# First feed-forward block: the two-trip rolled loops of the vector, gpsimd, scalar and tensor engines unrolled in Python, with the look-ahead stages bounded by the pair count

A Trainium2 kernel in raw Bass, reviewed for correctness before it was run.

## The reference

~~~python
import numpy as np
import jax
import jax.numpy as jnp
def _softmax(x, axis=-1):
    return jax.nn.softmax(x, axis=axis)
def _gelu(x):
    return jax.nn.gelu(x, approximate=True)
def _silu(x):
    return jax.nn.silu(x)
def _sigmoid(x):
    return jax.nn.sigmoid(x)
def _layernorm(x, axis=-1, eps=1e-05):
    m = jnp.mean(x, axis=axis, keepdims=True)
    v = jnp.var(x, axis=axis, keepdims=True)
    return (x - m) / jnp.sqrt(v + eps)
def _scatter_add(tgt, idx, src, axis=0):
    return tgt.at[idx].add(src)
def _segment_sum(src, seg, n):
    return jax.ops.segment_sum(src, seg, n)
kernel_name = 'mk_flamingo_gated_d2_seqx_r8_b98d10'
def setup_inputs(seed: int=0):
    np.random.seed(seed)
    _w = jnp.asarray
    def _rec_inputs():
        import jax
        import jax.numpy as jnp
        _rk = jax.random.key(seed)
        x = -0.0002928 + 1 * jax.random.normal(jax.random.fold_in(_rk, 1), (32, 128, 128), jnp.float32)
        _lenS = 128 - jax.random.randint(jax.random.fold_in(_rk, 7), (32,), 0, max(1, 128 // 4) + 1, jnp.int32)
        _lenS2 = 128 - jax.random.randint(jax.random.fold_in(_rk, 8), (32,), 0, max(1, 128 // 4) + 1, jnp.int32)
        _ctx_1024P = jax.random.normal(jax.random.fold_in(_rk, 11), (32, 16, 128), jnp.float32)
        _ctx_1024c = jax.random.dirichlet(jax.random.fold_in(_rk, 511), 0.3 * jnp.ones((16,), jnp.float32), (32, 128))
        _ctx_1024t = jnp.einsum('bsk,bkd->bsd', _ctx_1024c, _ctx_1024P)
        _ctx_1024t = _ctx_1024t * jax.lax.rsqrt(jnp.mean(jnp.square(_ctx_1024t)) + 1e-12) * 0.953939
        ctx_1024 = -1.39393e-06 + 0.999914 * (_ctx_1024t + 0.3 * jax.random.normal(jax.random.fold_in(_rk, 611), (32, 128, 128), jnp.float32))
        _g = jax.random.normal(jax.random.fold_in(_rk, 9001), (2, 2), jnp.float32)
        _g = jnp.sign(_g) * jnp.maximum(jnp.abs(_g), 1.0) + (_g == 0) * 1.0
        g_xattn = _g[0]
        g_ffn = _g[1]
        return (x, ctx_1024, g_xattn, g_ffn)
    x, ctx_1024, g_xattn, g_ffn = _rec_inputs()
    def _L0_xattn_setup():
        import jax, jax.numpy as jnp
        import numpy as np
        D_MODEL = 128
        NUM_HEADS = 16
        HEAD_DIM = D_MODEL // NUM_HEADS
        key = jax.random.key(seed)
        ks = jax.random.split(key, 11)
        B, S, D = (2, 256, D_MODEL)
        s = 1.0 / np.sqrt(D)
        inp = {'query': jax.random.normal(ks[0], (B, S, D), jnp.float32), 'key': jax.random.normal(ks[1], (B, S, D), jnp.float32), 'value': jax.random.normal(ks[2], (B, S, D), jnp.float32), 'Wq': jax.random.normal(ks[3], (D, D), jnp.float32) * s, 'bq': jnp.zeros((D,), jnp.float32), 'Wk': jax.random.normal(ks[4], (D, D), jnp.float32) * s, 'bk': jnp.zeros((D,), jnp.float32), 'Wv': jax.random.normal(ks[5], (D, D), jnp.float32) * s, 'bv': jnp.zeros((D,), jnp.float32), 'Wo': jax.random.normal(ks[6], (D, D), jnp.float32) * s, 'bo': jnp.zeros((D,), jnp.float32)}
        return inp
    _L0_xattn_all = _L0_xattn_setup()
    _L0_xattn_in = {k: v for k, v in _L0_xattn_all.items() if k in ('Wq', 'bq', 'Wk', 'bk', 'Wv', 'bv', 'Wo', 'bo')}
    del _L0_xattn_all
    def _L0_ffn_setup():
        import jax, jax.numpy as jnp
        import numpy as np
        MICRO_BATCHES = 2
        TOP_K = 2
        NUM_EXPERTS = 8
        B, S, D = (4, 512, 128)
        H = 4 * D
        key = jax.random.key(seed)
        ks = jax.random.split(key, 8)
        s = 0.02
        return {'x': jax.random.normal(ks[0], (B, S, D), jnp.float32), 'ln_scale': jnp.ones((D,), jnp.float32), 'ln_bias': jnp.zeros((D,), jnp.float32), 'attn_w': jax.random.normal(ks[1], (D, D), jnp.float32) * s, 'attn_b': jnp.zeros((D,), jnp.float32), 'gate_w': jax.random.normal(ks[2], (NUM_EXPERTS, D), jnp.float32) * s, 'w1': jax.random.normal(ks[3], (NUM_EXPERTS, D, H), jnp.float32) * s, 'b1': jnp.zeros((NUM_EXPERTS, H), jnp.float32), 'w2': jax.random.normal(ks[4], (NUM_EXPERTS, H, D), jnp.float32) * s, 'b2': jnp.zeros((NUM_EXPERTS, D), jnp.float32), 'next_w': jax.random.normal(ks[5], (D, D), jnp.float32) * s, 'next_b': jnp.zeros((D,), jnp.float32)}
    _L0_ffn_all = _L0_ffn_setup()
    _L0_ffn_in = {k: v for k, v in _L0_ffn_all.items() if k in ('ln_scale', 'ln_bias', 'attn_w', 'attn_b', 'gate_w', 'w1', 'b1', 'w2', 'b2', 'next_w', 'next_b')}
    del _L0_ffn_all
    def _L1_xattn_setup():
        import jax, jax.numpy as jnp
        import numpy as np
        B, N, D_MODEL, H, DH = (2, 256, 128, 16, 64)
        SCALE = DH ** (-0.5)
        key = jax.random.key(seed)
        ks = jax.random.split(key, 6)
        def lin(k, fan_in, shape):
            return jax.random.normal(k, shape, dtype=jnp.float32) / np.sqrt(fan_in)
        return {'x': jax.random.normal(ks[0], (B, N, D_MODEL), dtype=jnp.float32), 'context': jax.random.normal(ks[1], (B, N, D_MODEL), dtype=jnp.float32), 'Wq': lin(ks[2], D_MODEL, (D_MODEL, H * DH)), 'Wk': lin(ks[3], D_MODEL, (D_MODEL, H * DH)), 'Wv': lin(ks[4], D_MODEL, (D_MODEL, H * DH)), 'Wo': lin(ks[5], H * DH, (H * DH, D_MODEL)), 'bo': jnp.zeros((D_MODEL,), dtype=jnp.float32)}
    _L1_xattn_all = _L1_xattn_setup()
    _L1_xattn_in = {k: v for k, v in _L1_xattn_all.items() if k in ('Wq', 'Wk', 'Wv', 'Wo', 'bo')}
    del _L1_xattn_all
    def _L1_ffn_setup():
        import jax, jax.numpy as jnp
        import numpy as np
        S, B, H, I, E = (64, 2, 128, 352, 8)
        key = jax.random.key(seed)
        ks = jax.random.split(key, 5)
        return {'hidden_states': jax.random.normal(ks[0], (S, B, H), dtype=jnp.float32), 'router_w': jax.random.normal(ks[1], (E, H), dtype=jnp.float32) * 0.02, 'gate_w': jax.random.normal(ks[2], (E, I, H), dtype=jnp.float32) * 0.02, 'up_w': jax.random.normal(ks[3], (E, I, H), dtype=jnp.float32) * 0.02, 'down_w': jax.random.normal(ks[4], (E, H, I), dtype=jnp.float32) * 0.02}
    _L1_ffn_all = _L1_ffn_setup()
    _L1_ffn_in = {k: v for k, v in _L1_ffn_all.items() if k in ('router_w', 'gate_w', 'up_w', 'down_w')}
    del _L1_ffn_all
    return {'x': x, 'ctx_1024': ctx_1024, 'g_xattn': g_xattn, 'g_ffn': g_ffn, 'L0_xattn_Wq': _L0_xattn_in['Wq'], 'L0_xattn_bq': _L0_xattn_in['bq'], 'L0_xattn_Wk': _L0_xattn_in['Wk'], 'L0_xattn_bk': _L0_xattn_in['bk'], 'L0_xattn_Wv': _L0_xattn_in['Wv'], 'L0_xattn_bv': _L0_xattn_in['bv'], 'L0_xattn_Wo': _L0_xattn_in['Wo'], 'L0_xattn_bo': _L0_xattn_in['bo'], 'L0_ffn_ln_scale': _L0_ffn_in['ln_scale'], 'L0_ffn_ln_bias': _L0_ffn_in['ln_bias'], 'L0_ffn_attn_w': _L0_ffn_in['attn_w'], 'L0_ffn_attn_b': _L0_ffn_in['attn_b'], 'L0_ffn_gate_w': _L0_ffn_in['gate_w'], 'L0_ffn_w1': _L0_ffn_in['w1'], 'L0_ffn_b1': _L0_ffn_in['b1'], 'L0_ffn_w2': _L0_ffn_in['w2'], 'L0_ffn_b2': _L0_ffn_in['b2'], 'L0_ffn_next_w': _L0_ffn_in['next_w'], 'L0_ffn_next_b': _L0_ffn_in['next_b'], 'L1_xattn_Wq': _L1_xattn_in['Wq'], 'L1_xattn_Wk': _L1_xattn_in['Wk'], 'L1_xattn_Wv': _L1_xattn_in['Wv'], 'L1_xattn_Wo': _L1_xattn_in['Wo'], 'L1_xattn_bo': _L1_xattn_in['bo'], 'L1_ffn_router_w': _L1_ffn_in['router_w'], 'L1_ffn_gate_w': _L1_ffn_in['gate_w'], 'L1_ffn_up_w': _L1_ffn_in['up_w'], 'L1_ffn_down_w': _L1_ffn_in['down_w']}
def reference(x, ctx_1024, g_xattn, g_ffn, L0_xattn_Wq, L0_xattn_bq, L0_xattn_Wk, L0_xattn_bk, L0_xattn_Wv, L0_xattn_bv, L0_xattn_Wo, L0_xattn_bo, L0_ffn_ln_scale, L0_ffn_ln_bias, L0_ffn_attn_w, L0_ffn_attn_b, L0_ffn_gate_w, L0_ffn_w1, L0_ffn_b1, L0_ffn_w2, L0_ffn_b2, L0_ffn_next_w, L0_ffn_next_b, L1_xattn_Wq, L1_xattn_Wk, L1_xattn_Wv, L1_xattn_Wo, L1_xattn_bo, L1_ffn_router_w, L1_ffn_gate_w, L1_ffn_up_w, L1_ffn_down_w):
    import jax
    import jax.numpy as jnp
    def _L0_xattn_ref(query, key, value, Wq, bq, Wk, bk, Wv, bv, Wo, bo):
        import jax, jax.numpy as jnp
        import numpy as np
        D_MODEL = 128
        NUM_HEADS = 16
        HEAD_DIM = D_MODEL // NUM_HEADS
        B, S, D = query.shape
        H, Hd = (NUM_HEADS, HEAD_DIM)
        Q = (query @ Wq.T + bq).reshape(B, S, H, Hd).transpose(0, 2, 1, 3)
        K = (key @ Wk.T + bk).reshape(B, S, H, Hd).transpose(0, 2, 1, 3)
        V = (value @ Wv.T + bv).reshape(B, S, H, Hd).transpose(0, 2, 1, 3)
        scale = 1.0 / jnp.sqrt(jnp.asarray(Hd, Q.dtype))
        scores = jnp.einsum('bhqd,bhkd->bhqk', Q, K) * scale
        attn = jax.nn.softmax(scores, axis=-1)
        out = jnp.einsum('bhqk,bhkd->bhqd', attn, V)
        out = out.transpose(0, 2, 1, 3).reshape(B, S, D)
        return out @ Wo.T + bo
    def _L0_ffn_ref(x, ln_scale, ln_bias, attn_w, attn_b, gate_w, w1, b1, w2, b2, next_w, next_b):
        import jax, jax.numpy as jnp
        import numpy as np
        MICRO_BATCHES = 2
        TOP_K = 2
        NUM_EXPERTS = 8
        B, S, D = (4, 512, 128)
        H = 4 * D
        b, s, d = x.shape
        flat = x.reshape(b * s, d)
        mu = jnp.mean(flat, axis=-1, keepdims=True)
        var = jnp.mean((flat - mu) ** 2, axis=-1, keepdims=True)
        xn = (flat - mu) * jax.lax.rsqrt(var + 1e-05) * ln_scale + ln_bias
        x_attn = xn @ attn_w.T + attn_b + flat
        logits = x_attn @ gate_w.T
        _vals, _idx = jax.lax.top_k(logits, TOP_K)
        e = w1.shape[0]
        n = b * s // (MICRO_BATCHES * e)
        xe = x_attn.reshape(MICRO_BATCHES, e, n, d)
        h = jax.nn.gelu(jnp.einsum('mend,edh->menh', xe, w1) + b1[None, :, None, :], approximate=False)
        eo = jnp.einsum('menh,ehd->mend', h, w2) + b2[None, :, None, :]
        eo = eo.reshape(b * s, d)
        out = jax.nn.gelu(eo @ next_w.T + next_b, approximate=False)
        return out.reshape(b, s, d)
    def _L1_xattn_ref(x, context, Wq, Wk, Wv, Wo, bo):
        import jax, jax.numpy as jnp
        import numpy as np
        B, N, D_MODEL, H, DH = (2, 256, 128, 16, 64)
        SCALE = DH ** (-0.5)
        b, n, _ = x.shape
        m = context.shape[1]
        q = (x @ Wq).reshape(b, n, H, DH)
        k = (context @ Wk * SCALE).reshape(b, m, H, DH)
        v = (context @ Wv).reshape(b, m, H, DH)
        scores = jnp.einsum('bihd,bjhd->bhij', q, k)
        attn = jax.nn.softmax(scores, axis=-1)
        out = jnp.einsum('bhij,bjhd->bihd', attn, v)
        out = out.reshape(b, n, H * DH)
        return out @ Wo + bo
    def _L1_ffn_ref(hidden_states, router_w, gate_w, up_w, down_w):
        import jax, jax.numpy as jnp
        import numpy as np
        S, B, H, I, E = (64, 2, 128, 352, 8)
        router_logits = jnp.einsum('sbh,eh->sbe', hidden_states, router_w)
        routing_indices = jnp.argmax(router_logits, axis=-1)
        out = jnp.zeros_like(hidden_states)
        for e in range(E):
            mask = (routing_indices == e)[..., None]
            xe = jnp.where(mask, hidden_states, 0.0)
            g = jnp.einsum('sbh,ih->sbi', xe, gate_w[e])
            u = jnp.einsum('sbh,ih->sbi', xe, up_w[e])
            ye = jnp.einsum('sbi,hi->sbh', jax.nn.silu(g) * u, down_w[e])
            out = out + jnp.where(mask, ye, 0.0)
        return out
    x = x + jnp.tanh(g_xattn[0]) * _L0_xattn_ref(_layernorm(x, axis=-1), ctx_1024, ctx_1024, L0_xattn_Wq, L0_xattn_bq, L0_xattn_Wk, L0_xattn_bk, L0_xattn_Wv, L0_xattn_bv, L0_xattn_Wo, L0_xattn_bo)
    x = x + jnp.tanh(g_ffn[0]) * _L0_ffn_ref(_layernorm(x, axis=-1), L0_ffn_ln_scale, L0_ffn_ln_bias, L0_ffn_attn_w, L0_ffn_attn_b, L0_ffn_gate_w, L0_ffn_w1, L0_ffn_b1, L0_ffn_w2, L0_ffn_b2, L0_ffn_next_w, L0_ffn_next_b)
    x = x + jnp.tanh(g_xattn[1]) * _L1_xattn_ref(_layernorm(x, axis=-1), ctx_1024, L1_xattn_Wq, L1_xattn_Wk, L1_xattn_Wv, L1_xattn_Wo, L1_xattn_bo)
    x = x + jnp.tanh(g_ffn[1]) * _L1_ffn_ref(_layernorm(x, axis=-1), L1_ffn_router_w, L1_ffn_gate_w, L1_ffn_up_w, L1_ffn_down_w)
    return x
_drawn_inputs = setup_inputs
def setup_inputs(seed=0):
    import zlib
    import numpy as np
    out = dict(_drawn_inputs(seed))
    spreads = {'g_ffn': (-1.0, 0.6),
     'L0_xattn_bq': (0.0, 0.509),
     'L0_xattn_bk': (0.0, 0.8),
     'L0_xattn_bv': (0.0, 0.1),
     'L0_xattn_bo': (0.0, 0.1),
     'L0_ffn_ln_scale': (1.0, 0.6),
     'L0_ffn_ln_bias': (0.0, 0.8),
     'L0_ffn_attn_b': (0.0, 0.8),
     'L0_ffn_b1': (0.0, 0.8),
     'L0_ffn_b2': (0.0, 0.8),
     'L0_ffn_next_b': (0.0, 0.1),
     'L1_xattn_bo': (0.0, 0.1)}
    factors = {'L0_ffn_attn_w': 8.0,
     'L0_ffn_w1': 8.0,
     'L0_ffn_w2': 8.0,
     'L0_ffn_next_w': 6.797,
     'L1_ffn_router_w': 8.0,
     'L1_ffn_gate_w': 8.0,
     'L1_ffn_up_w': 8.0,
     'L1_ffn_down_w': 8.0}
    for name, (base, spread) in spreads.items():
        noise = np.random.default_rng([zlib.crc32(name.encode()), seed]).standard_normal(out[name].shape)
        drawn = base * np.exp(spread * noise) if base else spread * noise
        out[name] = jnp.asarray(drawn.astype(out[name].dtype))
    for name, factor in factors.items():
        out[name] = (out[name] * factor).astype(out[name].dtype)
    return out
~~~

## The kernel before

This version passed the check below.

Parts that the change does not touch are left out, as marked.

~~~python
from contextlib import ExitStack
import numpy as np
import concourse.bass as bass
from concourse import mybir
ALU = mybir.AluOpType
ACT = mybir.ActivationFunctionType
F32 = mybir.dt.float32
F16 = mybir.dt.float16
BF16 = mybir.dt.bfloat16
I32 = mybir.dt.int32
AX = mybir.AxisListType
P = 128
B = 32
PAIRS = B // 2
H = 16
D0 = P // H
G = 32
HD1 = 64
E = 8
H0 = 4
I1 = 352
CHUNKS = ((0, 128), (128, 128), (256, 96))
EPS = 1e-5
TILES = B + E - 1
AHEAD = 8
TILES_STEP = 3
EARLY_STEPS = 4
EARLY = EARLY_STEPS * TILES_STEP
EARLY_PAIRS = 10
LEFT = TILES - EARLY
LISTED = TILES + 2 * TILES_STEP
REGION = B * P + P
CONSTS = 4 + 3 * E + TILES_STEP
WARM_UP = 8
SPLIT = 2 * E * I1 + 2 * H * HD1
SPLIT_FROM, SPLIT_TO = 8, 28
SPLIT_STEP = SPLIT // (SPLIT_TO - SPLIT_FROM)
ROW = P + 4
DEVIATION, SHIFT, TOKEN = P, P + 1, P + 3
# ... lines 40 to 47 left out
def prepare(nc, ctx, normed, raw, A, k):
    def sb(name, shape, dt=F32):
        return ctx.enter_context(nc.sbuf_tensor(name, shape, dt))
# ... lines 51 to 85 left out
    k.expert_rows = nc.dram_tensor("expert_rows", (E * REGION + (LISTED - B) * P, ROW), F32, kind="Internal").ap()
    k.rows_cleared = ctx.enter_context(nc.semaphore("rows_cleared"))
    k.x_landed = ctx.enter_context(nc.semaphore("x_landed"))
    k.more_landed = ctx.enter_context(nc.semaphore("more_landed"))
    k.g_landed = ctx.enter_context(nc.semaphore("g_landed"))
    k.router_landed = ctx.enter_context(nc.semaphore("router_landed"))
    k.router, k.router_c = (k.downT[0:E, 2, n, :] for n in (4, 5))
    k.router_bn = k.downT[0:E, 2, 6, 0:8]
    k.bias_landed = ctx.enter_context(nc.semaphore("bias_landed"))
    k.picks_ready = ctx.enter_context(nc.semaphore("picks_ready"))
    k.ffn0_landed = ctx.enter_context(nc.semaphore("ffn0_landed"))
    k.norms = Norms(nc, normed, k)
    k.pick_strip = k.norms.shared[:, 1, 1].rearrange("p u n -> p (u n)").bitcast(BF16).rearrange("p (j n) -> p j n", j=4)
    k.w_raw = raw.enter_context(nc.sbuf_tensor("w_raw", [P, SPLIT], F32))
    k.wvT = raw.enter_context(nc.sbuf_tensor("wvT", [P, H // 2, P], F32))
    k.wo1 = raw.enter_context(nc.sbuf_tensor("wo1", [P, H // 2, P], F32))
    k.norms.xn = k.w_raw[:, 0:8 * P].rearrange("p (w s u n) -> p w s u n", w=2, s=2, u=2)
    k.late_landed = ctx.enter_context(nc.semaphore("late_landed"))
    k.folded = ctx.enter_context(nc.semaphore("folded"))
    k.M_hi_ready = ctx.enter_context(nc.semaphore("M_hi_ready"))
    k.M_lo_ready = ctx.enter_context(nc.semaphore("M_lo_ready"))
    k.split_landed = ctx.enter_context(nc.semaphore("split_landed"))
    k.early_landed = ctx.enter_context(nc.semaphore("early_landed"))
    k.rows_landed = [ctx.enter_context(nc.semaphore("rows_landed_" + name)) for name in ("even", "odd")]
    k.down_landed = ctx.enter_context(nc.semaphore("down_landed"))
    with ExitStack() as tmp:
        def tb(name, shape, dt=F32):
            return tmp.enter_context(nc.sbuf_tensor(name, shape, dt))
        def sem(name):
            return tmp.enter_context(nc.semaphore(name))
# ... lines 116 to 118 left out
        warm_bank = tmp.enter_context(nc.psum_tensor("setup_bank", [P, 512], F32))
        names = "small_landed zeroed const_ready split_hi numbered selected".split()
        small_landed, zeroed, const_ready, split_hi, numbered, selected = map(sem, names)
        with nc.Block() as block:
            @block.sync
            def _(sp):
# ... lines 125 to 130 left out
            def _(pool):
                nc.gpsimd.memset(k.ident[:, :], 0.0).then_inc(const_ready, 1)
                nc.gpsimd.iota(numbers[:, :], pattern=[[P, B]], base=0, channel_multiplier=1).then_inc(numbered, 1)
                pool.wait_ge(const_ready, 1)
                nc.gpsimd.affine_select(out=k.ident[:, :], in_=k.ident[:, :], compare_op=ALU.not_equal, fill=1.0,
                                        base=0, pattern=[[-1, P]], channel_multiplier=1).then_inc(const_ready, 1)
                pool.wait_ge(const_ready, 2)
# ... lines 138 to 154 left out
            def _(dve):
                nc.vector.memset(k.stack_sel[:, :, :, :, :], 0.0).then_inc(zeroed, 1)
                dve.wait_ge(const_ready, 2)
                nc.vector.tensor_reduce(picks[:, :], k.ident[:, :].rearrange("p (r g) -> p g r", g=G)[:, 0:4, :], AX.X, ALU.add).then_inc(selected, 1)
                dve.wait_ge(zeroed, 1)
                for n, copies in enumerate((slice(0, 4, 2), slice(1, 4, 2), slice(0, 2), slice(2, 4))):
                    nc.vector.tensor_copy(k.stack_sel[:, n, :, copies, :],
                                          k.ident[:, :].rearrange("p (h a d) -> p h a d", h=H, a=1).broadcast_to([P, H, 2, D0])).then_inc(selected, 1)
                dve.wait_ge(selected, 1)
                nc.vector.tensor_copy(k.pick_strip[:, :, :], picks[:, :].rearrange("p (j a) -> p j a", a=1).broadcast_to([P, 4, P])).then_inc(selected, 1)
# ... lines 165 to 182 left out
LOADED = (0, 2, 8, 16, 24, 32)
FIRST_LOADS = 16 * 2
BIAS_LOADS = 16 * 6
TOKEN_LOADS = 16 * 2 * (len(LOADED) - 3)
# ... lines 187 to 190 left out
def load_weights(nc, sp, A, k, batches_done):
# ... lines 192 to 196 left out
    for t, name in ((k.wvT, "L1_xattn_Wv"), (k.wo1, "L1_xattn_Wo")):
        sp.dma_start(t[:, :, :], A[name].rearrange("(j p) n -> p j n", p=P)).then_inc(k.late_landed, 16)
    for t, name in ((k.attn_wT, "L0_ffn_attn_w"), (k.next_wT, "L0_ffn_next_w")):
        sp.dma_start(t[:, :], A[name]).then_inc(k.ffn0_landed, 16)
        ffn0 += 16
    for n, name in enumerate(("L0_ffn_ln_scale", "L0_ffn_ln_bias", "L0_ffn_attn_b", "L0_ffn_next_b")):
        sp.dma_start(k.ffn_cols[:, n:n + 1], column(A[name])).then_inc(k.ffn0_landed, 16)
        ffn0 += 16
    sp.wait_ge(batches_done, 6)
    sp.dma_start(k.w1[:, :, :], A["L0_ffn_w1"].rearrange("e d h -> d e h")).then_inc(k.ffn0_landed, 16)
    sp.dma_start(k.w2[:, :, :, :].rearrange("p e c n -> p (e c) n"),
                 A["L0_ffn_w2"].rearrange("e (c p) n -> p (e c) n", p=P)).then_inc(k.ffn0_landed, 16)
    sp.dma_start(k.b1[:, :, :].rearrange("p e c -> p (e c)"), A["L0_ffn_b1"]).then_inc(k.ffn0_landed, 16)
    sp.dma_start(k.b2[:, :], A["L0_ffn_b2"]).then_inc(k.ffn0_landed, 16)
    return ffn0 + 64
def row_starts(nc, k, engine, i):
# ... lines 213 to 226 left out
class Norms:
    def __init__(self, nc, ctx, k):
        def sb(name, shape):
            return ctx.enter_context(nc.sbuf_tensor("n_" + name, shape, F32))
        def sem(name):
            return ctx.enter_context(nc.semaphore("n_" + name))
# ... lines 233 to 248 left out
    def statistics(self, dve, g, w, wait=True):
# ... lines 250 to 259 left out
        nc.vector.tensor_scalar(self.var[:, w, 1, :], self.stats[:, w, :, 1], 1.0 + EPS, EPS * EPS, ALU.mult, ALU.add).then_inc(self.var_ready, 1)
    def deviations(self, pool, g, w, wait=True):
        pool.wait_ge(self.var_ready, 2 * g + 2)
        if wait:
# ... lines 264 to 278 left out
def first_attention(nc, A, k):
    R = 4
    DEEP = 4
    FIRST, LAST = -5, B + 3
    LOOP = (1, 7)
    with ExitStack() as ctx:
        def sb(name, shape, dt=F32):
            return ctx.enter_context(nc.sbuf_tensor("l0_" + name, shape, dt))
        def sem(name):
            return ctx.enter_context(nc.semaphore("l0_" + name))
# ... lines 289 to 292 left out
        work = sb("work", [P, 2, 4])
        xn = k.norms.shared[:, 0]
        bias_row = sb("bias_row", [P, P])
        T_hi = sb("T_hi", [P, P], F16)
# ... lines 297 to 300 left out
        V = sb("V", [P, 2, H, G])
        neg_max = k.norms.shared[:, 1, 0]
        neg_maxT = sb("neg_maxT", [P, P], BF16)
        probs = (k.downT[:, 0:2].rearrange("p c e n -> p (c e n)").rearrange("p (r n) -> p r n", r=R),
                 k.M[:, :, :, :].rearrange("p a h n -> p (a h n)").bitcast(F32).rearrange("p (r n) -> p r n", r=R))
        sums = k.downT[:, 2].rearrange("p e n -> p (e n)")[:, 0:4 * P]
        inv = sb("inv", [P, H])
        heads_out, headsT = (k.norms.shared[:, 0, w, 1, :] for w in range(2))
        *a_bank, stack_bank, front_bank = k.fold_bank
        b_bank = [ctx.enter_context(nc.psum_tensor(f"l0_b{n}", [P, 512], F32)) for n in range(2)]
        misc_bank, sum_bank = (ctx.enter_context(nc.psum_tensor(f"l0_{name}", [P, 512], F32)) for name in ("misc", "sum_bank"))
# ... lines 312 to 320 left out
        def every_step(engine, step):
            for n in range(FIRST, DEEP * LOOP[0]):
                step(n, n, lambda ahead, n=n: 0 <= n + ahead < B)
            with engine.Fori(*LOOP) as i:
                for s in range(DEEP):
                    step(DEEP * i + s, DEEP * LOOP[0] + s, lambda ahead: True)
# ... lines 327 to 337 left out
        with nc.Block() as block:
# ... lines 339 to 350 left out
            def _(dve):
# ... lines 352 to 397 left out
                def divide(n):
                    O = sum_bank[:, :].rearrange("p (h g) -> p h g", g=G)
# ... lines 400 to 405 left out
                def heads_transposed(n):
                    dve.wait_ge(heads_moved, n + 1)
                    nc.vector.tensor_copy(headsT[:, :], misc_bank[:, P:2 * P]).then_inc(headsT_ready, 1)
                def add_to_x(n):
                    dve.wait_ge(projected, n + 1)
                    dve.wait_ge(bias_added, n + 1)
                    nc.vector.tensor_tensor(row(k.x_sb, n), projected_bank(n)[:, 2 * P:3 * P], row(k.x_sb, n), ALU.add).then_inc(x_done, 1)
                def step(n, s, live):
# ... lines 414 to 431 left out
                    if live(-3):
                        add_to_x(n - 3)
                    if live(0):
                        maxima_out(n)
# ... lines 436 to 451 left out
                    if isinstance(n, int):
                        if n == FIRST + 1:
                            prime()
                        if n == 0:
                            k.norms.prime()
                        if n in (B - 4, B - 3):
                            dve.wait_ge(k.norms.primed, 2)
                            k.norms.statistics(dve, n - B + 4, n - B + 4, wait=False)
                        if n in (B - 2, B - 1):
                            k.norms.normalised(dve, n - B + 2, n - B + 2)
                        if n in (B - 1, B):
                            k.norms.statistics(dve, n - B + 3, (n - B + 3) % 2)
                        if n > B:
                            k.folded_lo(dve, n - B - 1)
                every_step(dve, step)
            @block.gpsimd
            def _(pool):
# ... lines 469 to 492 left out
                pool.wait_ge(k.split_landed, 16 * 4)
                with pool.Fori(SPLIT_FROM // DEEP, SPLIT_TO // DEEP) as i:
                    for s in range(DEEP):
                        step(DEEP * i + s, DEEP + s, lambda ahead: True)
                        split(DEEP * i + s - SPLIT_FROM)
                pool.wait_ge(late_zeroed, 5)
                for half in range(2):
# ... lines 500 to 502 left out
                    pool.wait_ge(k.picks_ready, half + 1)
                pool.wait_ge(k.norms.primed, 2)
                for g in range(4):
                    k.norms.deviations(pool, g, g % 2, wait=g > 1)
            @block.scalar
            def _(act):
# ... lines 509 to 516 left out
                def projected_hi(n, s):
                    act.wait_ge(qk_done, n + 1)
                    for m in range(2):
                        nc.scalar.activation(qk_hi[:, s % 2, m, :], front_bank[:, (2 + m) * P:(3 + m) * P], ACT.Identity,
                                             bias=k.bias0[:, m:m + 1]).then_inc(qk_hi_ready, 1)
                def stacked(n, s, m, done, ready):
                    act.wait_ge(done, n + 1)
# ... lines 524 to 551 left out
                for n in range(4):
                    act.wait_ge(k.folded, n // 2 + 1)
                    nc.scalar.activation(k.M_hi[:, there(n), :], k.fold_bank[n][:, :].rearrange("p (h n) -> p h n", h=4), ACT.Identity, scale=k.tg[:, 1:2])\
                        .then_inc(k.M_hi_ready, 1)
            @block.tensor
            def _(pe):
                def transpose(n, s):
# ... lines 559 to 561 left out
                    if s >= 4:
                        pe.wait_ge(V_ready, n - 3)
                    nc.tensor.transpose(front_bank[:, 0:P], xn[:, s % 2, 0, :], k.ident[:, :]).then_inc(T_moved, 1)
                def project(n, beside):
                    if not beside:
# ... lines 567 to 603 left out
                def transpose_maxima(n, s, beside):
                    if not beside:
                        pe.wait_ge(max_ready, R * n + R)
                    nc.tensor.transpose(misc_bank[:, 0:P], neg_max[:, s % 2, :], k.ident[:, :]).then_inc(maxT_moved, 1)
                def score_by_key(n, s, unit):
                    if unit == 0:
# ... lines 610 to 631 left out
                def transpose_sums(n):
                    pe.wait_ge(sums_ready, n + 1)
                    for j in range(4):
                        last = nc.tensor.transpose(sum_bank[:, j * P:j * P + P], sums[:, j * P:j * P + P], k.ident[:, :])
                    last.then_inc(sums_moved, 1)
                def transpose_heads(n, s, beside):
                    pe.wait_ge(heads_ready, n + 1)
                    if not beside and s >= 1:
                        pe.wait_ge(x_done, n)
                    nc.tensor.transpose(misc_bank[:, P:2 * P], heads_out[:, :], k.ident[:, :]).then_inc(heads_moved, 1)
                def project_heads(n):
                    pe.wait_ge(headsT_ready, n + 1)
# ... lines 644 to 651 left out
                def step(n, s, live):
# ... lines 653 to 688 left out
                    if isinstance(n, int) and n == -1:
                        pe.wait_ge(centred, 3)
                        nc.tensor.transpose(misc_bank[:, 0:E], k.router_c[:, :], k.ident[0:E, 0:E]).then_inc(router_moved, 1)
                for n in range(WARM_UP):
                    nc.tensor.matmul(sum_bank[:, :], k.pick_strip[:, 0, :], k.pick_strip[:, :, :].rearrange("p j n -> p (j n)"),
                                     start=True, stop=True)
                every_step(pe, step)
def first_ffn(nc, A, k, norms):
    with ExitStack() as ctx:
        def sb(name, shape, dt=F32):
            return ctx.enter_context(nc.sbuf_tensor("f0_" + name, shape, dt))
        def sem(name):
            return ctx.enter_context(nc.semaphore("f0_" + name))
        unit = sb("unit", [P, 3])
        znT = sb("znT", [P, 2, 2, 2 * P])
        xaT = sb("xaT", [P, 2 * P])
        hid = sb("hid", [P, H0, 2 * P])
        eoT = sb("eoT", [P, 2 * P])
        outT = sb("outT", [P, 2 * P])
        t_bank, attn_bank, eo_bank, next_bank = (ctx.enter_context(nc.psum_tensor(f"f0_bank{n}", [P, 512], F32)) for n in range(4))
        hid_bank = k.fold_bank
        names = ("primed T_moved T_ready attn_done xa_ready "
                 "hid_done hid_ready eo_done eo_ready next_done outT_ready back_done x_done").split()
        (primed, T_moved, T_ready, attn_done, xa_ready,
         hid_done, hid_ready, eo_done, eo_ready, next_done, outT_ready, back_done, x_done) = map(sem, names)
        with nc.Block() as block:
            @block.sync
            def _(sp):
                for c, (c0, rows) in enumerate(CHUNKS):
                    sp.dma_start(k.downT[0:rows, c, :, :].rearrange("p e n -> p (e n)"), A["L1_ffn_down_w"][c0:c0 + rows, :]).then_inc(k.down_landed, 16)
            @block.vector
            def _(dve):
                nc.vector.memset(unit[:, 0:1], 0.0).then_inc(primed, 1)
                nc.vector.memset(unit[:, 2:3], 0.0).then_inc(x_done, 2)
                dve.wait_ge(k.ffn0_landed, k.ffn0_total)
                def transposed(g, w):
                    dve.wait_ge(T_moved, g + 1)
                    nc.vector.tensor_copy(znT[:, w, 0, :], t_bank[:, 0:2 * P]).then_inc(T_ready, 1)
                    nc.vector.tensor_scalar(znT[:, w, 1, :], t_bank[:, 2 * P:4 * P], k.ffn_cols[:, 0:1], k.ffn_cols[:, 1:2],
                                            ALU.mult, ALU.add).then_inc(T_ready, 1)
                def attended(g, w):
                    dve.wait_ge(T_ready, 2 * g + 1)
                    dve.wait_ge(attn_done, g + 1)
                    nc.vector.scalar_tensor_tensor(out=xaT[:, :], in0=attn_bank[:, 0:2 * P], scalar=k.ffn_cols[:, 2:3],
                                                   in1=znT[:, w, 0, :], op0=ALU.add, op1=ALU.add).then_inc(xa_ready, 1)
                def add_to_x(g):
                    dve.wait_ge(back_done, g + 1)
                    for u in range(2):
                        nc.vector.scalar_tensor_tensor(out=norms.x(2 * g + u), in0=attn_bank[:, (2 + u) * P:(3 + u) * P], scalar=k.tg[:, 2:3],
                                                       in1=norms.x(2 * g + u), op0=ALU.mult, op1=ALU.add).then_inc(x_done, 1)
                k.folded_lo(dve, 2)
                transposed(0, 0)
                k.folded_lo(dve, 3)
                attended(0, 0)
                transposed(1, 1)
                norms.normalised(dve, 2, 0)
                with dve.Fori(0, 2) as m:
                    for e in range(E):
                        g, w = m * E + e, 1 - e % 2
                        attended(g + 1, w)
                        transposed(g + 2, 1 - w)
                        norms.normalised(dve, g + 3, w)
                        norms.statistics(dve, g + 4, 1 - w)
                        add_to_x(g)
            @block.gpsimd
            def _(pool):
                with pool.Fori(0, 2) as m:
                    for e in range(E):
                        norms.deviations(pool, m * E + e + 4, e % 2)
            @block.scalar
            def _(act):
                act.wait_ge(primed, 1)
                nc.scalar.activation(unit[:, 1:2], unit[:, 0:1], ACT.Gelu)
                act.wait_ge(k.ffn0_landed, k.ffn0_total)
                def hidden(g, e):
                    for c in range(H0):
                        act.wait_ge(hid_done, H0 * g + c + 1)
                        nc.scalar.activation(hid[:, c, :], hid_bank[c][:, 0:2 * P], ACT.Gelu, bias=k.b1[:, e, c:c + 1])\
                            .then_inc(hid_ready, 1)
                hidden(0, 0)
                with act.Fori(0, 2) as m:
                    for e in range(E):
                        g = m * E + e
                        act.wait_ge(eo_done, g + 1)
                        nc.scalar.activation(eoT[:, :], eo_bank[:, 0:2 * P], ACT.Identity, bias=k.b2[:, e:e + 1]).then_inc(eo_ready, 1)
                        act.wait_ge(next_done, g + 1)
                        nc.scalar.activation(outT[:, :], next_bank[:, 0:2 * P], ACT.Gelu, bias=k.ffn_cols[:, 3:4]).then_inc(outT_ready, 1)
                        hidden(g + 1, (e + 1) % E)
            @block.tensor
            def _(pe):
                pe.wait_ge(k.ffn0_landed, k.ffn0_total)
                def transpose(g, w):
                    pe.wait_ge(norms.ready, 4 * g + 4)
                    for s in range(2):
                        for u in range(2):
                            last = nc.tensor.transpose(t_bank[:, (2 * s + u) * P:(2 * s + u + 1) * P], norms.xn[:, w, s, u, :], k.ident[:, :])
                    last.then_inc(T_moved, 1)
                def attend(g, w, back=True):
                    pe.wait_ge(T_ready, 2 * g + 2)
                    if back:
                        pe.wait_ge(x_done, 2 * g)
                    nc.tensor.matmul(attn_bank[:, 0:2 * P], k.attn_wT[:, :], znT[:, w, 1, :], start=True, stop=True).then_inc(attn_done, 1)
                def first_product(g, e):
                    pe.wait_ge(xa_ready, g + 1)
                    for c in range(H0):
                        nc.tensor.matmul(hid_bank[c][:, 0:2 * P], k.w1[:, e, c * P:c * P + P], xaT[:, :],
                                         start=True, stop=True).then_inc(hid_done, 1)
                keep_awake(nc, k, eo_bank, 3)
                transpose(0, 0)
                keep_awake(nc, k, eo_bank, 4)
                attend(0, 0, back=False)
                transpose(1, 1)
                keep_awake(nc, k, eo_bank, 1)
                first_product(0, 0)
                with pe.Fori(0, 2) as m:
                    for e in range(E):
                        g = m * E + e
                        for c in range(H0):
                            pe.wait_ge(hid_ready, H0 * g + c + 1)
                            last = nc.tensor.matmul(eo_bank[:, 0:2 * P], k.w2[:, e, c, :], hid[:, c, :], start=c == 0, stop=c == H0 - 1)
                        last.then_inc(eo_done, 1)
                        attend(g + 1, 1 - e % 2)
                        transpose(g + 2, e % 2)
                        pe.wait_ge(eo_ready, g + 1)
                        nc.tensor.matmul(next_bank[:, 0:2 * P], k.next_wT[:, :], eoT[:, :], start=True, stop=True).then_inc(next_done, 1)
                        first_product(g + 1, (e + 1) % E)
                        pe.wait_ge(outT_ready, g + 1)
                        for u in range(2):
                            last = nc.tensor.transpose(attn_bank[:, (2 + u) * P:(3 + u) * P], outT[:, u * P:u * P + P], k.ident[:, :])
                        last.then_inc(back_done, 1)
class SecondFfn:
    U = TILES_STEP
    STEPS = TILES // TILES_STEP
    RESULTS = 3
    def __init__(self, nc, ctx, k):
        self.nc, self.k = nc, k
        U = self.U
        self.WIDE = len(CHUNKS) * P
        first = k.w2[:, :, :, :].rearrange("p e c n -> p (e c n)")
        second = k.w1[:, 4:8, :].rearrange("p e n -> p (e n)")
        at = 0
        def part(width):
            nonlocal at
            at += width
            return first[:, at - width:at]
        self.hn = part(U * P).rearrange("p (v n) -> p v n", v=U)
        self.T_hi, self.T_lo = (part(U * P).bitcast(F16).rearrange("p (b n) -> p b n", b=2) for _ in range(2))
        self.silu, self.hid = (part(2 * I1).rearrange("p (b n) -> p b n", b=2) for _ in range(2))
        self.hidT = part(2 * self.WIDE).rearrange("p (b n) -> p b n", b=2)
        self.rows_last = part(2 * ROW).rearrange("p (v n) -> p v n", v=2)
        self.result = second[:, 0:self.RESULTS * U * P].rearrange("p (b v n) -> p b v n", b=self.RESULTS, v=U)
        self.taker = ctx.enter_context(nc.sbuf_tensor("f1_taker", [P, 2], F32))
        self.token = ctx.enter_context(nc.sbuf_tensor("f1_token", [P, self.RESULTS, U], mybir.dt.uint32))
        names = ("taker_ready hn_ready T_moved T_hi_ready T_lo_ready gate_done up_done "
                 "silu_ready hid_ready hidT_moved hidT_ready down_done token_ready result_ready stored_0 stored_1 stored_2").split()
        (self.taker_ready, self.hn_ready, self.T_moved, self.T_hi_ready, self.T_lo_ready, self.gate_done, self.up_done,
         self.silu_ready, self.hid_ready, self.hidT_moved, self.hidT_ready, self.down_done, self.token_ready, self.result_ready,
         *self.stored) = (ctx.enter_context(nc.semaphore("f1_" + name)) for name in names)
        self.experts = {}
    def banks(self, t, out, gate, up, hT):
        self.t_bank, self.out_bank, self.gate_bank, self.up_bank, self.hT_bank = t, out, gate, up, hT
    def row(self, n, first=0, end=P):
        return self.k.x_sb[:, n, first:end]
    def transposed_lo(self, dve, i):
        U, p = self.U, i % 2
        dve.wait_ge(self.T_hi_ready, U * i + U)
        self.nc.vector.tensor_tensor(self.T_lo[:, p, :], self.t_bank[:, 0:U * P], self.T_hi[:, p, :], ALU.subtract).then_inc(self.T_lo_ready, U)
    def hidden(self, dve, i, v):
        n = self.U * i + v
        w = n % 2
        dve.wait_ge(self.up_done, n + 1)
        dve.wait_ge(self.silu_ready, n + 1)
        self.nc.vector.tensor_tensor(self.hid[:, w, :], self.up_bank[w][:, 0:I1], self.silu[:, w, :], ALU.mult).then_inc(self.hid_ready, 1)
    def results(self, dve, i, v):
        nc, U, p = self.nc, self.U, i % self.RESULTS
# ... lines 864 to 871 left out
    def vector_step(self, dve, i):
        for v in range(self.U):
            if i < self.STEPS:
                self.hidden(dve, i, v)
            if v == 1 and i + 1 < self.STEPS:
                self.transposed_lo(dve, i + 1)
# ... lines 878 to 897 left out
    def normalised(self, act, i, v):
# ... lines 899 to 901 left out
        else:
            act.wait_ge(self.k.rows_landed[i % 2], 16 * self.U * (i // 2 - 1))
        self.nc.scalar.activation(self.hn[:, v, :], self.row(n), ACT.Identity, bias=self.row(n, SHIFT, SHIFT + 1),
                                  scale=self.row(n, DEVIATION, DEVIATION + 1)).then_inc(self.hn_ready, 1)
    def transposed_hi(self, act, i):
# ... lines 907 to 917 left out
    def scalar_step(self, act, i):
        U = self.U
# ... lines 920 to 948 left out
    def transpose(self, pe, i):
        U = self.U
        pe.wait_ge(self.hn_ready, U * i + U)
        for v in range(U):
            last = self.nc.tensor.transpose(self.t_bank[:, v * P:v * P + P], self.hn[:, v, :], self.k.ident[:, :])
        last.then_inc(self.T_moved, 1)
    def first_products(self, pe, i, v):
# ... lines 956 to 962 left out
        T = [t[:, p, v * P:v * P + P] for t in (self.T_hi, self.T_lo)]
# ... lines 964 to 966 left out
    def transpose_hidden(self, pe, n):
        pe.wait_ge(self.hid_ready, n + 1)
        if n:
            pe.wait_ge(self.hidT_ready, n)
        for c, (c0, height) in enumerate(CHUNKS):
            last = self.nc.tensor.transpose(self.hT_bank[0:height, c * P:c * P + P], self.hid[:, n % 2, c0:c0 + height], self.k.ident[:, :])
        last.then_inc(self.hidT_moved, 1)
    def second_product(self, pe, n):
# ... lines 975 to 997 left out
def second_attention(nc, k, out):
    Q = 4
    with ExitStack() as ctx:
        def sb(name, shape, dt=F32):
            return ctx.enter_context(nc.sbuf_tensor("l1_" + name, shape, dt))
        def sem(name):
            return ctx.enter_context(nc.semaphore("l1_" + name))
# ... lines 1005 to 1016 left out
        Z = sb("Z", [P, 2, H, P + 1])
# ... lines 1018 to 1063 left out
        tz_bank, qk_bank = (ctx.enter_context(nc.psum_tensor(f"l1_{name}", [P, 512], F32)) for name in ("tz", "qk_bank"))
        a_bank, b_bank, pv_bank = (
            [ctx.enter_context(nc.psum_tensor(f"l1_{name}{n}", [P, 512], F32)) for n in range(2)]
# ... lines 1067 to 1076 left out
        FIRST_ORDER = ((1, 0), (1, 1), (0, 0), (0, 1))
        first_T = [b_bank[0][:, n * P:n * P + P] for n in range(2)]
        first_qk = (qk_bank, b_bank[1], qk_bank, b_bank[1])
        SIDE = 2 * (P + 1)
        HALVES = tuple(slice(HD1 * n, HD1 * n + HD1) for n in range(2))
        ffn.banks(tz_bank, pv_bank[0], (qk_bank, a_bank[0]), (a_bank[1], b_bank[0]), b_bank[1])
        def slots_of(j):
            return slot_last if isinstance(j, int) and j == PAIRS - 1 else slot_i
        def route_place(j, v):
            return pv_bank[1][:, v * P:v * P + P] if isinstance(j, int) and j == PAIRS - 1 else pv_bank[1 - v][:, SIDE:SIDE + P]
        def rows_of(j):
            return ffn.rows_last if isinstance(j, int) and j == PAIRS - 1 else rows
        def row(t, n):
            return t[:, bass.ds(n, 1), 0:P].rearrange("p a n -> p (a n)")
        EARLY_LISTED = 22
        with nc.Block() as block:
# ... lines 1093 to 1103 left out
            def _(dve):
# ... lines 1105 to 1134 left out
                def sums(n, w, m):
                    O = pv_bank[m % 2][:, 0:2 * (P + 1)].rearrange("p (h n) -> p h n", h=2)
# ... lines 1137 to 1261 left out
                def list_left(part):
                    if part == 0:
                        dve.wait_ge(placing, 5 * PAIRS)
                        dve.wait_ge(early_listed, EARLY_LISTED)
                        nc.vector.scalar_tensor_tensor(out=tiles_i[:, :], in0=ends[0:1, :], scalar=float(P - 1), in1=region_left[:, :],
# ... lines 1267 to 1400 left out
                dve.wait_ge(consts, CONSTS)
                with dve.Fori(1, EARLY_PAIRS + 1) as i:
                    for u in range(2):
                        step(2 * i + u, u, i - 1)
                for i in range(EARLY_PAIRS + 1, EARLY_PAIRS + 3):
                    for u in range(2):
                        step(2 * i + u, u, i - 1, listed=12 * (i - EARLY_PAIRS - 1) + 6 * u if i == EARLY_PAIRS + 1 or u == 0 else 18)
                with dve.Fori(EARLY_PAIRS + 3, PAIRS - 1) as i:
                    for u in range(2):
                        step(2 * i + u, u, i - 1)
                for u in range(2):
                    step(B - 2 + u, u, PAIRS - 2, left=1 - u)
                for m in range(6, 8):
                    sums(B - 1, 1, m)
                j = PAIRS - 1
                ffn.hidden(dve, 0, 0)
                ffn.transposed_lo(dve, 1)
                ffn.hidden(dve, 0, 1)
                for v in range(2):
                    rows_transposed(j, v)
                rows_summed(j)
                ffn.hidden(dve, 0, 2)
                dve.wait_ge(row_summed, 2 * j + 2)
                rows_aggregated(j)
# ... lines 1425 to 1429 left out
                for part in range(2):
                    chosen_out(j, part)
                ffn.hidden(dve, 1, 0)
                ffn.results(dve, 0, 1)
                ranks_out(j)
                for part in range(4):
                    put(j, part)
                ffn.hidden(dve, 1, 1)
                for part in range(3):
                    list_left(part)
# ... lines 1440 to 1442 left out
                ffn.results(dve, 0, 2)
                ffn.hidden(dve, 1, 2)
                for part in range(6, 8):
                    list_left(part)
                ffn.results(dve, 1, 0)
                for part in range(8, 10):
                    list_left(part)
                ffn.hidden(dve, 2, 0)
                list_left(10)
                ffn.results(dve, 1, 1)
                ffn.hidden(dve, 2, 1)
                ffn.transposed_lo(dve, 3)
                ffn.results(dve, 1, 2)
                ffn.hidden(dve, 2, 2)
                ffn.results(dve, 2, 0)
                ffn.hidden(dve, 3, 0)
                ffn.results(dve, 2, 1)
                ffn.hidden(dve, 3, 1)
                ffn.results(dve, 2, 2)
                ffn.hidden(dve, 3, 2)
# ... lines 1463 to 1467 left out
            def _(pool):
# ... lines 1469 to 1472 left out
                def take(column, semaphore, value):
                    pool.wait_ge(semaphore, value)
                    nc.gpsimd.tensor_tensor(taker[:, column:column + 1], taker[:, 0:1], taker[:, 0:1], ALU.add)
                def bias(n, column):
                    take(column, xn_ready, n + 1)
                    nc.gpsimd.tensor_tensor(row(k.x_sb, n), row(k.x_sb, n), bias_row[:, :], ALU.add).then_inc(bias_added, 1)
                def deviations(j):
                    pool.wait_ge(row_var_ready, 2 * j + 2)
                    nc.gpsimd.tensor_tensor(rows_of(j)[:, :, DEVIATION], row_var[:, :], row_half[:, :], ALU.pow).then_inc(row_rstd_ready, 1)
# ... lines 1482 to 1632 left out
            def _(pe):
                def transpose(n, w, place=None):
                    pe.wait_ge(xn_ready, n + 1)
                    if place is None:
                        pe.wait_ge(Z_ready, Q * n - Q + 2)
                        place = tz_bank[:, 0:P]
                    nc.tensor.transpose(place, xn[:, w, :], k.ident[:, :]).then_inc(T_moved, 1)
                def project(n, m, u, first=None, bank=qk_bank):
                    if first is None:
# ... lines 1642 to 1680 left out
                def transpose_maxima(n):
                    pe.wait_ge(max_ready, 4 * n + 4)
                    nc.tensor.transpose(a_bank[0][:, 0:P], neg_max[:, :], k.ident[:, :]).then_inc(maxT_moved, 1)
                def score_by_key(n, w, u):
                    if u == 0:
# ... lines 1686 to 1698 left out
                def route_transpose(j, v):
                    pe.wait_ge(x_done, 2 * j + v + 3)
                    nc.tensor.transpose(route_place(j, v), rows_of(j)[:, v, 0:P], k.ident[:, :]).then_inc(rowsT_moved, 1)
                def route_logits(j):
                    pe.wait_ge(rowsT_ready, 2 * j + 2)
# ... lines 1704 to 1831 left out
def build(nc, A, out):
    with ExitStack() as ctx:
        k = Setup()
        with ExitStack() as normed:
            with ExitStack() as raw, ExitStack() as banks:
                prepare(nc, ctx, normed, raw, A, k)
                k.fold_bank = [banks.enter_context(nc.psum_tensor(f"fold_bank{n}", [P, 512], F32)) for n in range(4)]
# ... lines 1839 to 1841 left out
_NAMES = ['x', 'ctx_1024', 'g_xattn', 'g_ffn', 'L0_xattn_Wq', 'L0_xattn_bq', 'L0_xattn_Wk', 'L0_xattn_bk', 'L0_xattn_Wv',
# ... lines 1843 to 1845 left out
def kernel(**inputs):
# ... lines 1847 to 1863 left out
    for name in _NAMES:
# ... lines 1865 to 1867 left out
        A[name] = nc.dram_tensor("in_" + name, a.shape, mybir.dt.from_np(a.dtype), kind="ExternalInput").ap()
    out = nc.dram_tensor("out", (B, P, P), F32, kind="ExternalOutput").ap()
# ... lines 1870 to 1873 left out
~~~

## The change

The software pipeline of `first_ffn` ran as `Fori(0, 2)` over eight experts on four engines. Its look-ahead stages ran past the last pair and computed results that nothing used. The new version unrolls the sixteen pairs with `range(PAIRS)` and guards each look-ahead stage with `g + k < PAIRS`. This removes the loop edges and the wasted transposes, products, activations and statistics at the tail.

~~~diff
--- before.py
+++ after.py
@@ -741,21 +741,23 @@
                 k.folded_lo(dve, 3)
                 attended(0, 0)
                 transposed(1, 1)
                 norms.normalised(dve, 2, 0)
-                with dve.Fori(0, 2) as m:
-                    for e in range(E):
-                        g, w = m * E + e, 1 - e % 2
+                for g in range(PAIRS):
+                    w = 1 - g % 2
+                    if g + 1 < PAIRS:
                         attended(g + 1, w)
+                    if g + 2 < PAIRS:
                         transposed(g + 2, 1 - w)
+                    if g + 3 < PAIRS:
                         norms.normalised(dve, g + 3, w)
+                    if g + 4 < PAIRS:
                         norms.statistics(dve, g + 4, 1 - w)
-                        add_to_x(g)
+                    add_to_x(g)
             @block.gpsimd
             def _(pool):
-                with pool.Fori(0, 2) as m:
-                    for e in range(E):
-                        norms.deviations(pool, m * E + e + 4, e % 2)
+                for g in range(4, PAIRS):
+                    norms.deviations(pool, g, g % 2)
             @block.scalar
             def _(act):
                 act.wait_ge(primed, 1)
                 nc.scalar.activation(unit[:, 1:2], unit[:, 0:1], ACT.Gelu)
@@ -765,16 +767,16 @@
                         act.wait_ge(hid_done, H0 * g + c + 1)
                         nc.scalar.activation(hid[:, c, :], hid_bank[c][:, 0:2 * P], ACT.Gelu, bias=k.b1[:, e, c:c + 1])\
                             .then_inc(hid_ready, 1)
                 hidden(0, 0)
-                with act.Fori(0, 2) as m:
-                    for e in range(E):
-                        g = m * E + e
-                        act.wait_ge(eo_done, g + 1)
-                        nc.scalar.activation(eoT[:, :], eo_bank[:, 0:2 * P], ACT.Identity, bias=k.b2[:, e:e + 1]).then_inc(eo_ready, 1)
-                        act.wait_ge(next_done, g + 1)
-                        nc.scalar.activation(outT[:, :], next_bank[:, 0:2 * P], ACT.Gelu, bias=k.ffn_cols[:, 3:4]).then_inc(outT_ready, 1)
-                        hidden(g + 1, (e + 1) % E)
+                for g in range(PAIRS):
+                    e = g % E
+                    act.wait_ge(eo_done, g + 1)
+                    nc.scalar.activation(eoT[:, :], eo_bank[:, 0:2 * P], ACT.Identity, bias=k.b2[:, e:e + 1]).then_inc(eo_ready, 1)
+                    act.wait_ge(next_done, g + 1)
+                    nc.scalar.activation(outT[:, :], next_bank[:, 0:2 * P], ACT.Gelu, bias=k.ffn_cols[:, 3:4]).then_inc(outT_ready, 1)
+                    if g + 1 < PAIRS:
+                        hidden(g + 1, (g + 1) % E)
             @block.tensor
             def _(pe):
                 pe.wait_ge(k.ffn0_landed, k.ffn0_total)
                 def transpose(g, w):
@@ -799,24 +801,26 @@
                 attend(0, 0, back=False)
                 transpose(1, 1)
                 keep_awake(nc, k, eo_bank, 1)
                 first_product(0, 0)
-                with pe.Fori(0, 2) as m:
-                    for e in range(E):
-                        g = m * E + e
-                        for c in range(H0):
-                            pe.wait_ge(hid_ready, H0 * g + c + 1)
-                            last = nc.tensor.matmul(eo_bank[:, 0:2 * P], k.w2[:, e, c, :], hid[:, c, :], start=c == 0, stop=c == H0 - 1)
-                        last.then_inc(eo_done, 1)
+                for g in range(PAIRS):
+                    e = g % E
+                    for c in range(H0):
+                        pe.wait_ge(hid_ready, H0 * g + c + 1)
+                        last = nc.tensor.matmul(eo_bank[:, 0:2 * P], k.w2[:, e, c, :], hid[:, c, :], start=c == 0, stop=c == H0 - 1)
+                    last.then_inc(eo_done, 1)
+                    if g + 1 < PAIRS:
                         attend(g + 1, 1 - e % 2)
+                    if g + 2 < PAIRS:
                         transpose(g + 2, e % 2)
-                        pe.wait_ge(eo_ready, g + 1)
-                        nc.tensor.matmul(next_bank[:, 0:2 * P], k.next_wT[:, :], eoT[:, :], start=True, stop=True).then_inc(next_done, 1)
-                        first_product(g + 1, (e + 1) % E)
-                        pe.wait_ge(outT_ready, g + 1)
-                        for u in range(2):
-                            last = nc.tensor.transpose(attn_bank[:, (2 + u) * P:(3 + u) * P], outT[:, u * P:u * P + P], k.ident[:, :])
-                        last.then_inc(back_done, 1)
+                    pe.wait_ge(eo_ready, g + 1)
+                    nc.tensor.matmul(next_bank[:, 0:2 * P], k.next_wT[:, :], eoT[:, :], start=True, stop=True).then_inc(next_done, 1)
+                    if g + 1 < PAIRS:
+                        first_product(g + 1, (g + 1) % E)
+                    pe.wait_ge(outT_ready, g + 1)
+                    for u in range(2):
+                        last = nc.tensor.transpose(attn_bank[:, (2 + u) * P:(3 + u) * P], outT[:, u * P:u * P + P], k.ident[:, :])
+                    last.then_inc(back_done, 1)
 class SecondFfn:
     U = TILES_STEP
     STEPS = TILES // TILES_STEP
     RESULTS = 3
~~~

## The check

The check is the build for the chip, then a run in the instruction-level simulator with its race detector on. The run must end, and the outputs must be finite and agree with the reference within bounds. The ways it can end:

A. it passes
B. a data race: two accesses to the same memory (SBUF, PSUM or DRAM) that nothing orders, a PSUM bank conflict among them
C. a semaphore race: a wait that different increments can meet, or an increment or clear that is not ordered with a wait and can change what the wait sees
D. deadlock or hang: instructions wait on each other for ever, whether the build finds the cycle, the simulator stops, or the run times out
E. NaN or inf turns up in an output or on the way
F. wrong values: finite, but they differ from the reference by more than the check allows
G. a read of memory that was never written or still holds another tile's data, or an access out of bounds
H. the build refuses the kernel: no space, an operand or instruction that the hardware rules do not allow, or a check of the builder such as low-precision accumulation
I. the chip stops the program with an error

## The review, before the run

The steady state keeps its order on every engine. `E` is even, so `g % 2` equals the old `e % 2`, and `g % E` picks the same weights. The risk lies at the tail, where dropping a stage also drops the waits inside it.

**Producer and consumer counts at the tail.**
- `norms.statistics` now ends at pair 15. `deviations` runs over 4..15, and first attention already did 0..3.
- `normalised` covers 0..15: 0 and 1 earlier, 2 in the prologue, then 3..15. `transpose` and `transposed` both cover 0..15.
- `attend` and `attended` cover 0..15. So do `first_product` and `hidden`.
- The last waits are `hid_ready` 64, `eo_ready` 16, `outT_ready` 16 and `back_done` 16, and each total is reached. No deadlock found.

**Buffers checked and found safe.**
- `hid`: `hidden(g + 1)` follows the `eo_done` wait of pair g.
- `eo_bank`, `next_bank`: the tensor engine waits `eo_ready` and `outT_ready` of pair g before pair g+1 overwrites them.
- `hid_bank`: `first_product(g + 1)` comes after `hid_ready` 4g+4.
- `t_bank`: `transpose(g + 2)` comes after the `T_ready` wait in `attend(g + 1)`. Both guards still hold at the last transpose, issued at g = 13.
- `znT`, `xaT`: `transposed` and `attended` wait on `T_moved` and `attn_done`, which the tensor engine raises after its earlier reads.
- `outT`: the scalar engine rewrites it after `next_done` g+1, which comes after the back transposes of pair g-1 in tensor order.
- `norms.xn`: `normalised(g + 3)` follows `transposed(g + 2)`, whose `T_moved` wait covers the earlier reads.
- Rows past pair 15 are no longer touched, which removes reads instead of adding any.

**`attn_bank`, columns 2P to 4P (the least trusted place).** The tensor engine writes this half with the back transposes of pair g. The vector engine reads it in `add_to_x(g)` after `back_done` g+1. The next back transposes overwrite the same columns, so they must come after that read.

The transposes themselves wait only for `outT_ready`, which comes from the scalar engine. The write-after-read guard is in `attend`: `pe.wait_ge(x_done, 2 * g)`. The priming memset gives `x_done` 2 and each `add_to_x` adds 2, so `x_done` is 2g+4 after `add_to_x(g)`.

In trip g, `attend(g + 1)` waits for 2g+2, which means `add_to_x(g - 1)` is done. That covers the back transposes later in the same trip. At g = 14, `attend(15)` waits for 30, so `add_to_x(13)` is covered.

At g = 15 the guard `if g + 1 < PAIRS` drops `attend(16)`, and with it the wait for `x_done` 32. The old overrun trip supplied that wait. What the tensor engine still waits for in that trip is `hid_ready` 61..64, `eo_ready` 16 and `outT_ready` 16.

All of these come from the scalar engine, whose own waits are `hid_done`, `eo_done` and `next_done`, raised by the tensor engine. No path leads back to the vector engine.

The last vector progress the tensor engine observes is `xa_ready` 16 in `first_product(15)`. `attended(15)` raises it, and that precedes `add_to_x(14)` in vector order. So the read of `attn_bank[:, 2P:4P]` by `add_to_x(14)` and the write by the back transposes of pair 15 are unordered.

In time, four Gelus, an Identity, a matmul and another Gelu probably separate them, so the values would likely be right. A detector that follows semaphores sees no edge. The Trainium skill's PSUM page says the hardware neither arbitrates nor stalls such accesses and that a bank must be guarded by semaphores.

**Numerics and build.** The operations and operands for pairs 0..15 are unchanged. Static integer indices replace loop registers, and `norms.x` and the norm stages already took integers in first attention.

Chances: A 9%, B 84%, C 2%, D 2%, E 0.5%, F 1%, G 0.5%, H 0.5%, I 0.5%.

Forecast: B.

## The result

The version failed with a data race.

~~~text
PsumBankConflict: PSUM bank conflict (core 0): PE WRITE(f0_bank1) and the earlier DVE READ(f0_bank1) both use PSUM bank 5, partitions 0-31, and nothing orders them: the earlier instruction is DVE instruction #804 and engine PE is only synchronized with DVE instructions through #802. Two engines may not access one 2048-byte PSUM bank within the same 32-partition quadrant at the same time, reads included and whether or not their bytes overlap (here partitions 0-127 on DVE and 0-127 on PE): the bank is one single-ported RAM per partition and the hardware does not arbitrate. On trn2 the NEFF runs to completion and NRT reports TRAINIUM_NC_ERROR_TYPE_PSUM_COLLISION (NRT_EXEC_COMPLETED_WITH_ERR, code 1004), a colliding read can return corrupted data and a colliding Activation or DVE write is mostly dropped; measured for every pairing of a PE write, an Activation read or write and a DVE read or write in one block, clean across quadrants and across banks. Order the two with a semaphore wait, or put them on different banks. (neuron-cc's scheduler fences such pairs, in a pass concourse does not run; Tile serializes the accesses to each PSUM bank.)
Prior Instruction I-3428 : DVE TensorScalarPtr out=[dt.float32@x_sb_set+3828:[[5280, 128], [1, 128]]] in=[dt.float32@f0_bank1_set+384:[[512, 128], [1, 128]], dt.float32@tg_set+2:[[4, 128], [1, 1]], dt.float32@x_sb_set+3828:[[5280, 128], [1, 128]]] op0=AluOpType.mult reverse0=False op1=AluOpType.add reverse1=False apply_transpose=False is_tensor_scalar_addr=False is_scalar_tensor_tensor=True is_tensor_tensor_scan=False negate_second_output=False  update:S[f0_x_done]++1
Current Instruction I-4091 :  PE Matmult wait:S[f0_outT_ready]>=16 out=[dt.float32@f0_bank1_set+256:[[512, 128], [1, 128]]] in=[dt.float32@ident_set:[[128, 128], [1, 128]], dt.float32@f0_outT_set:[[256, 128], [1, 128]]] start_tensor_calc=True stop_tensor_calc=True is_transpose=True tile_size=(128, 128) tile_position=(0, 0) 
~~~

## The repair

A later version passed the same check. Against the failing version:

~~~diff
--- before.py
+++ after.py
@@ -810,18 +810,20 @@
                     last.then_inc(eo_done, 1)
                     if g + 1 < PAIRS:
                         attend(g + 1, 1 - e % 2)
                     if g + 2 < PAIRS:
                         transpose(g + 2, e % 2)
                     pe.wait_ge(eo_ready, g + 1)
                     nc.tensor.matmul(next_bank[:, 0:2 * P], k.next_wT[:, :], eoT[:, :], start=True, stop=True).then_inc(next_done, 1)
                     if g + 1 < PAIRS:
                         first_product(g + 1, (g + 1) % E)
+                    else:
+                        pe.wait_ge(x_done, 2 * PAIRS)
                     pe.wait_ge(outT_ready, g + 1)
                     for u in range(2):
                         last = nc.tensor.transpose(attn_bank[:, (2 + u) * P:(3 + u) * P], outT[:, u * P:u * P + P], k.ident[:, :])
                     last.then_inc(back_done, 1)
 class SecondFfn:
     U = TILES_STEP
     STEPS = TILES // TILES_STEP
     RESULTS = 3
     def __init__(self, nc, ctx, k):
~~~

## Why

The two accesses meet in `attn_bank`, which the message calls `f0_bank1`, since the banks are unpacked in the order `t_bank, attn_bank, eo_bank, next_bank`. The tensor engine writes columns 2P to 4P with the back transposes of pair g, and the vector engine reads them in `add_to_x(g)`. The next pair's back transposes use the same columns.

The message can be placed exactly. The tensor instruction waits for `f0_outT_ready` >= 16. That is `pe.wait_ge(outT_ready, g + 1)` at g = 15, and its output offset of 256 is 2P, so it is the u = 0 transpose.

The earlier read has bank offset 384, which is 3P, so u = 1. Its `x_sb` offset is 3828 = 29 × 132, with `ROW` = 132. That is row 29 = 2 × 14 + 1, which gives `add_to_x(14)`.

In vector trip 14 the guards for g + 2, g + 3 and g + 4 are false. The engine instructions are therefore `attended(15)` and the two reads of `add_to_x(14)`. With #804 as the second read, #803 is the first and #802 is `attended(15)`. The tensor engine learnt of `attended(15)` through `xa_ready` 16, which `first_product(15)` waits for in its own trip 14. This agrees with "only synchronized with DVE instructions through #802".

Before the change, trip 15 held two links to the vector engine that cover `add_to_x(14)`.
- `attend(16)` waited for `x_done` 32. The priming 2 plus two for each of pairs 0 to 14 reaches 32 exactly when `add_to_x(14)` is done.
- `first_product(16)` waited for `xa_ready` 17, raised by `attended(16)`, which follows `add_to_x(14)` in vector order.

The guard `if g + 1 < PAIRS:` on the tensor engine removes both calls at g = 15, and their waits with them. What remains is `hid_ready` 61 to 64, `eo_ready` 16 and `outT_ready` 16. The scalar engine raises all of these, and in that tail it waits only on the tensor engine. In earlier trips `attend(g + 1)` still waits for 2g + 2 and covers `add_to_x(g - 1)`, so only the last trip is open.

The reported pair touches disjoint columns, 2P to 3P against 3P to 4P. It is refused because both use the same bank and quadrants and nothing orders them. The bytes also overlap across the two instruction pairs: the u = 0 transpose overwrites what #803 reads, and the u = 1 transpose what #804 reads.

The repair adds an `else:` and `pe.wait_ge(x_done, 2 * PAIRS)`, which runs only at g = 15. It waits for 32, the count the dropped `attend(16)` supplied, and `x_done` is incremented by the reading instructions themselves. This is a real edge from read to write, so it cures the fault.

It cannot deadlock. `add_to_x(14)` needs `back_done` 15, which the tensor engine raises at the end of its trip 14, before it reaches the new wait.

Those two lines are the whole repair. The unrolled vector, gpsimd and scalar parts and the other guards stay as they were, and that version passed, so they carried no fault that this check finds.

The run does not show whether the two accesses would have overlapped in time or whether any value would have been wrong. Restoring only the `xa_ready` link was not run.

## On a chip

The ordering is missing on the chip as well: the Trainium skill's PSUM page says that two engines in one bank and quadrant at once are not arbitrated, that colliding reads mostly return wrong data, and that the run ends with status 1004. Harm needs an actual overlap in time, or the back transposes of pair 15 coming before the reads of `add_to_x(14)`, and the code makes either unlikely, because four Gelus, an Identity and another Gelu come on the scalar engine, with matmuls among them, between the `outT_ready` that releases the back transposes of pair 14 and the one that releases those of pair 15, while `add_to_x(14)` is only two short vector instructions. Nothing shown measures this on a chip.

## The review in hindsight

The review was right in letter, place and trip. The deciding step was to treat each dropped call as a dropped set of waits, and then to list what the tensor engine still waits for at g = 15: "All of these come from the scalar engine, whose own waits are `hid_done`, `eo_done` and `next_done`, raised by the tensor engine. No path leads back to the vector engine." Its statement that `xa_ready` 16 from `attended(15)` is the last vector progress seen matches the tool's #802.

One omission is real but changes nothing. The review says of `x_done` 32 that "The old overrun trip supplied that wait", and does not say that `first_product(16)` also went, with its wait for `xa_ready` 17. That second link covered `add_to_x(14)` too, by vector program order. Its remark that the values "would likely be right" is neither confirmed nor refuted by the run.

## What to carry to other kernels

When an overrun or look-ahead stage is cut from the tail of a software pipeline, list the semaphore waits inside it as well as its work, because a later instruction in the same trip may depend on them. For the last trip, write down what each engine still waits for and check that every bank it writes has an edge from the last reader. Guard PSUM by bank and quadrant: the pair reported here touched disjoint columns of one bank.
